# A change to a kernel

A Trainium2 kernel in raw Bass for eight cores. Each change is traced through the code before it is run; then its result is given, and at the end why.

## The inputs

From the reference program:

~~~python
kernel_name = 'mk_xattn_ffn_d2_seqx_r8_9bd6ae'
~~~

The reference program's inputs, by name, type and shape, before any split over the cores:

~~~text
x: float32 [16, 256, 128]
ctx_1024: float32 [16, 1601, 128]
mask_BxSxS2_ik1: int32 [16, 256, 1601]
mask_BxS_ik0: int32 [16, 256]
L0_xattn_Wq: float32 [16, 128, 8]
L0_xattn_bq: float32 [16, 8]
L0_xattn_Wk: float32 [16, 128, 8]
L0_xattn_bk: float32 [16, 8]
L0_xattn_Wv: float32 [16, 128, 8]
L0_xattn_bv: float32 [16, 8]
L0_xattn_Wo: float32 [128, 128]
L0_xattn_bo: float32 [128]
L0_ffn_gate_w: float32 [128, 4]
L0_ffn_gate_b: float32 [4]
L0_ffn_dp_w1: float32 [128, 64]
L0_ffn_dp_b1: float32 [64]
L0_ffn_dp_w2: float32 [64, 1]
L0_ffn_dp_b2: float32 [1]
L0_ffn_ew1: float32 [4, 128, 256]
L0_ffn_eb1: float32 [4, 256]
L0_ffn_ew2: float32 [4, 256, 128]
L0_ffn_eb2: float32 [4, 128]
L1_xattn_Wq: float32 [128, 1024]
L1_xattn_Wkv: float32 [128, 2048]
L1_xattn_Wout: float32 [1024, 128]
L1_xattn_bout: float32 [128]
L1_ffn_Wr: float32 [128, 16]
L1_ffn_Wg: float32 [16, 128, 64]
L1_ffn_Wu: float32 [16, 128, 64]
L1_ffn_Wd: float32 [16, 64, 128]
L1_ffn_Sg: float32 [128, 128]
L1_ffn_Su: float32 [128, 128]
L1_ffn_Sd: float32 [128, 128]
~~~

## The kernel

This version passes the check below. Parts that the changes do not touch are left out, as marked.

~~~python
from contextlib import ExitStack
import numpy as np
import concourse.bass as bass
from concourse import mybir
F32 = mybir.dt.float32
F16 = mybir.dt.float16
BF16 = mybir.dt.bfloat16
I32 = mybir.dt.int32
ALU = mybir.AluOpType
ACT = mybir.ActivationFunctionType
AX = mybir.AxisListType
P = 128
BANK = 512
# ... lines 14 to 28 left out
class Jobs:
# ... lines 30 to 34 left out
    def bank(self, job):
        return self.place[job] % self.banks
    def filled(self, job):
        return self.place[job] + 1
# ... lines 39 to 54 left out
def keep_warm(nc, bank, rows, columns, n):
    for _ in range(n):
        nc.tensor.matmul(bank, rows, columns, start=True, stop=True)
class Layernorm:
    def __init__(self, nc, ctx, sh, tag, split, turned=None, xn=None, x16=None):
        self.nc, self.sh, self.split, self.x16, self.whole = nc, sh, split, x16, x16 is None
# ... lines 61 to 76 left out
        self.s_out = ctx.enter_context(nc.semaphore(f"{tag}_xnT_ready"))
    def vector(self, dve):
        nc, sh = self.nc, self.sh
# ... lines 80 to 89 left out
    def vector_out(self, dve):
        nc, sh = self.nc, self.sh
# ... lines 92 to 95 left out
        if self.whole:
            dve.wait_ge(self.s_turned, 1)
            nc.vector.tensor_copy(sh.xnT[:, :], self.turned).then_inc(self.s_out, 1)
# ... lines 99 to 108 left out
    def scalar_out(self, act):
        if self.split:
            act.wait_ge(self.s_turned, 1)
            self.nc.scalar.activation(self.x16[0][:, :], self.turned, ACT.Copy).then_inc(self.s_hi, 1)
def cross_attention_0(nc, sh, a, B, SQ):
    ctx_in, mask_in = a["ctx_1024"], a["mask_BxSxS2_ik1"]
    Wq, bq, Wk, bk, Wv, bv, Wo, bo = (a["L0_xattn_" + n] for n in ("Wq", "bq", "Wk", "bk", "Wv", "bv", "Wo", "bo"))
    SK = ctx_in.shape[1]
    H, D, DK = Wq.shape
    G, HG, CP = 4, 4, 4
    KT = tiles(SK)
    NT = len(KT)
    CH = tiles(SK, BANK)
    NC = len(CH)
    U = G * NT
    UNITS = B * U
    QT = SQ // P
    TT = sh.TT
    assert HG * CP * DK == P and H == G * HG and H * DK == P and QT == 2 and B == 2
    INNER = a["L1_xattn_Wq"].shape[1]
    TB = BANK // P
    SLOTS, SCORES, LAG, PV_LAG, AHEAD = 5, 5, 2, 4, 2
    W = HG * DK
    K0_PLACED = tuple((c,) for c in range(NC))
    lead_in = [("ctxT", 0, 0), ("bias",), ("k", 0, 0), ("q", 0, 0), ("mask", 0, 0), ("ctxT", 0, 1)]
# ... lines 134 to 152 left out
    order = lead_in + [j for u in range(UNITS) for j in at[u]] + [("y", B - 1)]
    jobs = Jobs([(j, "act" if j[:2] == ("ctxT", 0) and j[2] else "dve") for j in order], 2)
# ... lines 155 to 162 left out
    with ExitStack() as ctx:
        def sb(name, shape, dt=F32):
            return ctx.enter_context(nc.sbuf_tensor("a0_" + name, shape, dt))
        def ps(name, shape, dt=F32):
            return ctx.enter_context(nc.psum_tensor("a0_" + name, shape, dt))
        def sem(name):
            return ctx.enter_context(nc.semaphore("a0_" + name))
# ... lines 170 to 205 left out
        score = [ps(f"score{i}", [P, HG // 2, SQ]) for i in range(SCORES)]
        attn_acc = ps("attn_acc", [P, 2, SQ])
        bank = [ps(f"bank{i}", [P, BANK]) for i in range(2)]
# ... lines 209 to 228 left out
        s_filled = sem("bank_filled")
        s_emptied = {"dve": sem("bank_emptied_dve"), "act": sem("bank_emptied_act")}
# ... lines 231 to 239 left out
        s_pv = sem("pv_done")
# ... lines 241 to 245 left out
        def wait_emptied(eng, job):
            who, count = jobs.emptied(job)
            eng.wait_ge(s_emptied[who], count)
# ... lines 249 to 267 left out
        late.append((sh.b_out1[:, :], all_partitions(a["L1_xattn_bout"], D)))
        late.append((mask1_i[:, :], a["mask_BxS_ik0"].rearrange("b (q p) -> p (b q)", p=P)))
        @block.sync
        def _(sp):
            WHOLE = SK // P
            def load_ctx(b):
                sp.dma_start(ctx_rows[:, 0:TB, :], ctx_in[b, 0:BANK, :].rearrange("(t p) d -> p t d", p=P)).then_inc(s_ctx_head, 16)
            def load_ctx_rest(b):
                sp.dma_start(ctx_rows[:, TB:WHOLE, :],
                             ctx_in[b, BANK:WHOLE * P, :].rearrange("(t p) d -> p t d", p=P)).then_inc(s_ctx, 16)
# ... lines 278 to 293 left out
            load_mask(0, slice(0, BANK), s_mask_head)
# ... lines 295 to 298 left out
            load_mask(0, slice(BANK, SK), s_mask)
            for n, chunks in enumerate(K0_PLACED):
# ... lines 301 to 306 left out
                if n == len(K0_PLACED) - 2:
                    sp.wait_ge(s_filled, jobs.filled(("ctxT", 0, NC - 1)))
# ... lines 309 to 314 left out
            sp.wait_ge(s_fill, NC)
            load_mask(1, slice(0, BANK), s_mask_head)
            load_mask(1, slice(BANK, SK), s_mask)
# ... lines 318 to 320 left out
            wait_emptied(sp, ("k", 1, NC - 1))
# ... lines 322 to 332 left out
        def _(pool):
# ... lines 334 to 356 left out
            def scaled_v(n):
                b, u = divmod(n, U)
                g, t = divmod(u, NT)
                r, slot = KT[t][1], n % SLOTS
                if g == 0 and t % 4 == 0:
                    wait_emptied(pool, ("v", b, t // 4))
                if n >= SLOTS:
                    pool.wait_ge(s_pv, n - SLOTS + 1)
# ... lines 365 to 401 left out
            def split_ctx(b, c):
                w = slice(CH[c][0], CH[c][0] + CH[c][1])
                return halves([x[:, w] for x in sh.ctx16[b]], ctxT[b][:, w])
            def split_w1(pair, src, k):
                w = slice(k * BANK, (k + 1) * BANK)
# ... lines 407 to 423 left out
            for b in range(B):
                for c in range(NC):
# ... lines 426 to 428 left out
            for pair, src, scale in ((sh.wk1, wkv1_in[:, 0:INNER], True), (sh.wv1, wkv1_in[:, INNER:], False),
                                     (sh.wq1, wq1_in[:, :], True)):
                if scale:
                    preparations.append(scaled(src))
                for k in range(INNER // BANK):
                    preparations += split_w1(pair, src, k)
            assert len(preparations) <= U
            pool.wait_ge(s_const, 1)
            place_q(("q", 0, 0))
            pool.wait_ge(s_zero, SLOTS)
            for n in range(UNITS):
                b, u = divmod(n, U)
                scaled_v(n)
                for job in at[n + 1] if n + 1 < UNITS else []:
# ... lines 443 to 446 left out
                if n == U:
                    pool.wait_ge(s_late, 16 * len(late))
                    wait_emptied(pool, ("ctxT", B - 1, NC - 1))
                if 0 <= n - U < len(preparations):
                    preparations[n - U]()
        @block.tensor
        def _(pe):
            def project(b, groups):
                out = bank[jobs.bank(("y", b))]
                for g in groups:
                    pe.wait_ge(s_att, b * G + g + 1)
                    for q in range(QT):
                        mm = nc.tensor.matmul(out[:, q * P:(q + 1) * P], attn[:, g, q * P:(q + 1) * P],
                                              wo_T[:, g, :], start=(q == 0 and g == 0), stop=(g == G - 1),
                                              skip_group_check=True)
                return mm
            def job(j, groups_done=0):
                if jobs.free(j):
                    who, count = jobs.free(j)
                    pe.wait_ge(s_emptied[who], count)
                bk_ = bank[jobs.bank(j)]
                if j[0] == "ctxT":
                    _, b, c = j
                    pe.wait_ge(*((s_ctx, 16 * CTX_DMAS * (b + 1)) if c else (s_ctx_head, 16 * (b + 1))))
                    for t in range(4 * c, min(4 * c + 4, NT)):
                        r = KT[t][1]
                        mm = nc.tensor.transpose(bk_[:, (t % 4) * P:(t % 4) * P + r], ctx_rows[0:r, t, :],
                                                 sh.ident[0:r, 0:r])
                elif j[0] == "mask":
                    _, b, c = j
                    turned = bk_[:, :].bitcast(BF16)
                    pe.wait_ge(s_fill, b * NC + c + 1)
                    for t in range(4 * c, min(4 * c + 4, NT)):
                        s0, r = KT[t]
                        for q in range(QT):
                            at_ = (t % 4) * SQ + q * P
                            mm = nc.tensor.transpose(turned[0:r, at_:at_ + P], fill[:, q, s0:s0 + r], sh.ident_bf[:, :])
                elif j[0] == "q":
                    _, b, g = j
                    pe.wait_ge(s_wq_rows, G)
                    pe.wait_ge(ln.s_out, 1)
                    mm = nc.tensor.matmul(bk_[:, 0:SQ], wq_rows[:, g, :, :].rearrange("d c w -> d (c w)"),
                                          sh.xnT[:, b * SQ:(b + 1) * SQ], start=True, stop=True)
                elif j[0] == "bias":
                    pe.wait_ge(s_bq, 1)
                    mm = nc.tensor.transpose(bk_[:, 0:G], bq_rows[:, :, :].rearrange("g c w -> g (c w)"), sh.ident[0:G, 0:G])
                elif j[0] == "k":
# ... lines 494 to 497 left out
                    mm = nc.tensor.matmul(bk_[:, 0:r], w_in[:, 1, :, :].rearrange("d h k -> d (h k)"),
                                          ctxT[b][:, s0:s0 + r], start=True, stop=True)
                elif j[0] == "v":
# ... lines 501 to 503 left out
                    for t in range(4 * c, min(4 * c + 4, NT)):
                        s0, r = KT[t]
                        mm = nc.tensor.matmul(bk_[0:r, (t % 4) * P:(t % 4 + 1) * P], ctxT[b][:, s0:s0 + r],
                                              w_in[:, 2, :, :].rearrange("p h k -> p (h k)"), start=True, stop=True)
                elif j[0] == "wo":
                    pe.wait_ge(s_wide, 1 + G)
                    for g in range(G):
                        mm = nc.tensor.transpose(bk_[:, g * P:(g + 1) * P],
                                                 wo_wide[:, g, :, :].rearrange("p h k -> p (h k)"), sh.ident[:, :])
                elif j[0] == "y":
                    _, b = j
                    wait_emptied(pe, ("wo",))
                    mm = project(b, range(groups_done, G))
                mm.then_inc(s_filled, 1)
            def scores(n):
                b, u = divmod(n, U)
                g, t = divmod(u, NT)
                s0, r = KT[t]
# ... lines 522 to 525 left out
                elif t == 0:
# ... lines 527 to 529 left out
                for half in range(2):
                    w = 2 * n + half
                    if w >= SCORES:
                        pe.wait_ge(s_exp, w - SCORES + 1)
                    o = score[w % SCORES][0:r, :, :]
                    nc.tensor.matmul(o, k_op[b][g][:, s0:s0 + r], q_op[b][g][:, 2 * half:2 * half + 2, :],
# ... lines 536 to 539 left out
            def pv(n):
                b, u = divmod(n, U)
                g, t = divmod(u, NT)
                r = KT[t][1]
                pe.wait_ge(s_vn, n + 1)
                if t == 0 and n:
                    pe.wait_ge(s_att, b * G + g)
                for i in range(HG):
                    mm = nc.tensor.matmul(attn_acc[32 * i:32 * i + 32, g % 2, :], vn[n % SLOTS][0:r, i, :],
                                          e[n % SLOTS][0:r, i, :], start=(t == 0), stop=(t == NT - 1))
                mm.then_inc(s_pv, 1)
            pe.wait_ge(s_id, 3)
            keep_warm(nc, attn_acc[:, 0, 0:P], sh.ident_bf[:, :], sh.ident_bf[:, :], 20)
            job(lead_in[0])
            keep_warm(nc, attn_acc[:, 0, 0:P], sh.ident_bf[:, :], sh.ident_bf[:, :], 8)
            ln.tensor(pe)
            for j in lead_in[1:]:
                job(j)
            keep_warm(nc, attn_acc[:, 0, 0:P], sh.ident_bf[:, :], sh.ident_bf[:, :], 22)
            for n in range(AHEAD):
                scores(n)
            for n in range(UNITS):
                if n >= AHEAD:
                    scores(n)
                for j in at[n]:
                    job(j)
                if n >= PV_LAG:
                    pv(n - PV_LAG)
            for n in range(UNITS - PV_LAG, UNITS):
                pv(n)
                if n == UNITS - PV_LAG:
                    who, count = jobs.free(("y", B - 1))
                    pe.wait_ge(s_emptied[who], count)
                    wait_emptied(pe, ("wo",))
                    project(B - 1, range(G - 1))
            keep_warm(nc, score[0][:, 0, 0:P], sh.ident_bf[:, :], sh.ident_bf[:, :], 10)
            job(("y", B - 1), groups_done=G - 1)
            keep_warm(nc, score[0][:, 0, 0:P], sh.ident_bf[:, :], sh.ident_bf[:, :], 16)
# ... lines 578 to 588 left out
        def _(act):
# ... lines 590 to 592 left out
            def empty(j):
                if j in hi_by["act"]:
                    act.wait_ge(s_filled, jobs.filled(j))
# ... lines 596 to 601 left out
                    nc.scalar.activation(high_part(j), bank[jobs.bank(j)][:, 0:N], ACT.Identity,
                                         bias=bias).then_inc(s_hi["act"], 1)
                elif jobs.emptied(j)[0] == "act":
                    s0, r = CH[j[2]]
                    act.wait_ge(s_filled, jobs.filled(j))
                    nc.scalar.activation(ctxT[j[1]][:, s0:s0 + r], bank[jobs.bank(j)][:, 0:r],
                                         ACT.Copy).then_inc(s_emptied["act"], 1)
            for j in lead_in:
                empty(j)
            for n in range(UNITS):
                for j in at[n - 1] if n else []:
                    empty(j)
                r = KT[n % U % NT][1]
                if n >= SLOTS:
                    act.wait_ge(s_pv, n - SLOTS + 1)
                for i in range(HG):
# ... lines 618 to 620 left out
                    ex = nc.scalar.activation(e[n % SLOTS][0:r, i, :], score[w % SCORES][0:r, i % 2, :], ACT.Exp,
                                              bias=neg_max[n % SLOTS][0:r, i:i + 1],
                                              accum_out=total[n % SLOTS][0:r, i:i + 1])
# ... lines 624 to 627 left out
        def _(dve):
# ... lines 629 to 633 left out
            def fill_chunk(b, c):
                s0, r = CH[c]
                dve.wait_ge(*((s_mask, 16 * (b + 1)) if c else (s_mask_head, 16 * (b + 1))))
                if b and c == 0:
                    dve.wait_ge(s_filled, jobs.filled(("mask", b - 1, NC - 1)))
                nc.vector.tensor_scalar(fill[:, :, s0:s0 + r], mask_i[:, :, s0:s0 + r], 0.0, MASK_FILL,
                                        ALU.is_equal, ALU.mult).then_inc(s_fill, 1)
            def empty(j):
                if jobs.emptied(j)[0] != "dve":
                    return
                bk_ = bank[jobs.bank(j)]
                dve.wait_ge(s_filled, jobs.filled(j))
                if j[0] == "ctxT":
                    s0, r = CH[j[2]]
                    ins = nc.vector.tensor_copy(ctxT[j[1]][:, s0:s0 + r], bk_[:, 0:r])
                elif j[0] == "mask":
                    _, b, c = j
                    turned = bk_[:, :].bitcast(BF16)
                    lo, hi_ = 4 * c, min(4 * c + 4, NT)
                    r = KT[hi_ - 1][1]
                    if b:
                        dve.wait_ge(s_score, 2 * ((b - 1) * U + NT * (G - 1) + hi_))
                    ins = nc.vector.tensor_copy(fillT[0:r, lo:hi_, :],
                                                turned[0:r, 0:(hi_ - lo) * SQ].rearrange("p (t q) -> p t q", q=SQ))
                elif j[0] == "v":
                    _, b, c = j
                    lo, hi_ = 4 * c, min(4 * c + 4, NT)
                    r = KT[hi_ - 1][1]
                    if b:
                        dve.wait_ge(s_vn, (b - 1) * U + NT * (G - 1) + hi_)
                    ins = nc.vector.tensor_tensor(v[0:r, lo:hi_, :], bk_[0:r, 0:(hi_ - lo) * P].rearrange("p (t d) -> p t d", d=P),
                                                  bv_all[0:r, :].unsqueeze(1).to_broadcast([r, hi_ - lo, P]), ALU.add)
                elif j[0] == "bias":
                    ins = nc.vector.tensor_copy(bq_cols[:, :], bk_[:, 0:G])
                elif j[0] in "qk":
                    bias, N = bias_of(j)
                    hi = high_part(j)
                    if j in hi_by["dve"]:
                        target_free(dve, j)
                        nc.vector.tensor_scalar(hi, bk_[:, 0:N], bias, None, ALU.add).then_inc(s_hi["dve"], 1)
                    wait_hi(dve, j)
                    def rest(dst, rows):
                        return nc.vector.scalar_tensor_tensor(out=dst, in0=bk_[rows, 0:N], scalar=bias[rows, :], in1=hi[rows, :],
# ... lines 677 to 682 left out
                elif j[0] == "wo":
                    ins = nc.vector.tensor_copy(wo_T[:, :, :], bk_[:, :].rearrange("p (g d) -> p g d", g=G))
                elif j[0] == "y":
                    ins = nc.vector.tensor_tensor(yb[:, :, :], bk_[:, 0:QT * P].rearrange("p (q d) -> p q d", q=QT),
                                                  bo_all[:, :].unsqueeze(1).to_broadcast([P, QT, P]), ALU.add)
                ins.then_inc(s_emptied["dve"], 1)
                if j[0] == "y":
                    add_to_resid(j)
            def add_to_resid(j):
                b = j[1]
                wait_emptied(dve, j)
                x = sh.resid[:, b * QT:(b + 1) * QT, :]
                nc.vector.tensor_tensor(x, x, yb[:, :, :], ALU.add).then_inc(s_y, 1)
                dve.wait_ge(s_y, b * (1 + QT) + 1)
                for q in range(b * QT, (b + 1) * QT):
                    nc.vector.bn_stats(sh.stats[:, q, :], sh.resid[:, q, :]).then_inc(s_y, 1)
            def maximum(n):
                r = KT[n % U % NT][1]
                for w in (2 * n, 2 * n + 1):
                    dve.wait_ge(s_score, w + 1)
                    nc.vector.tensor_reduce(neg_max[n % SLOTS][0:r, w % 2 * 2:w % 2 * 2 + 2],
                                            score[w % SCORES][0:r, :, :], AX.X, ALU.max,
                                            negate=True).then_inc(s_max, 1)
            def reciprocal(n):
                r, slot = KT[n % U % NT][1], n % SLOTS
                dve.wait_ge(s_exp, 2 * n + 2)
                if n >= SLOTS:
                    dve.wait_ge(s_vn, n - SLOTS + 1)
                nc.vector.reciprocal(recip[slot][0:r, :], total[slot][0:r, :]).then_inc(s_rec, 1)
            def copy_attn(bg):
                b, g = divmod(bg, G)
                dve.wait_ge(s_pv, (bg + 1) * NT)
                if b:
                    dve.wait_ge(s_filled, jobs.filled(("y", b - 1)))
# ... lines 717 to 720 left out
            empty(lead_in[0])
            ln.vector_out(dve)
            empty(lead_in[1])
            fill_chunk(0, 0)
            for j in lead_in[2:]:
# ... lines 726 to 728 left out
            for n in range(UNITS):
# ... lines 730 to 739 left out
            for n in range(UNITS - LAG, UNITS):
# ... lines 741 to 743 left out
            dve.wait_ge(s_y, B * (1 + QT))
def moe_ffn_0(nc, sh):
    TT, DH = sh.TT, sh.DH
# ... lines 747 to 749 left out
    CH = tiles(sh.ctx16[0][0].shape[1], BANK)
    NC = len(CH)
    assert HC == 2 and TT * P == BANK and TT * (DH + E) <= BANK
    HBANKS, HIDS, YBANKS, VBANKS = 3, 4, 2, 2
    with ExitStack() as ctx:
        def sb(name, shape, dt=F32):
            return ctx.enter_context(nc.sbuf_tensor("f0_" + name, shape, dt))
        def ps(name):
            return ctx.enter_context(nc.psum_tensor("f0_" + name, [P, BANK], F32))
        def sem(name):
            return ctx.enter_context(nc.semaphore("f0_" + name))
        routed = sb("routed", [P, TT, DH + E])
        dp_prod = sb("dp_prod", [P, TT, DH])
# ... lines 763 to 771 left out
        hid = [sb(f"hid{i}", [P, BANK]) for i in range(HIDS)]
        hbank = [ps(f"hbank{i}") for i in range(HBANKS)]
        ybank = [ps(f"ybank{i}") for i in range(YBANKS)]
        rbank = ps("rbank")
        vbank = [ps(f"vbank{i}") for i in range(VBANKS)]
        early = [("k", c) for c in range(NC)] + [("v", t) for t in range(V_EARLY)]
# ... lines 778 to 797 left out
        def _(pe):
            def project(m):
# ... lines 800 to 804 left out
                for i, (x, y) in enumerate(PASSES):
                    if kind == "k":
                        s0, r = CH[n]
                        mm = nc.tensor.matmul(out[:, 0:r], sh.wk1[x][:, 0:P], sh.ctx16[0][y][:, s0:s0 + r],
                                              start=(i == 0), stop=(i == 2))
                    else:
                        mm = nc.tensor.matmul(out[:, :], sh.ctx16[0][x][:, n * P:(n + 1) * P], sh.wv1[y][:, 0:BANK],
                                              start=(i == 0), stop=(i == 2))
                mm.then_inc(s_vfilled, 1)
            def hidden(n):
                e, c = divmod(n, HC)
                if n == HBANKS - 1:
                    pe.wait_ge(ln.s_out, 1)
# ... lines 818 to 825 left out
            def router():
                pe.wait_ge(ln.s_out, 1)
                for t in range(TT):
                    mm = nc.tensor.matmul(rbank[:, t * (DH + E):(t + 1) * (DH + E)], sh.xnT[:, t * P:(t + 1) * P],
                                          sh.w_router0[:, :], start=True, stop=True)
                mm.then_inc(s_router, 1)
            def out(e):
# ... lines 833 to 835 left out
                nc.tensor.matmul(y[:, :], sh.ones[:, :], sh.b2_rows[:, e, :].unsqueeze(1).to_broadcast([3, TT, D]),
                                 start=True, stop=False, skip_group_check=True)
                for c in range(HC):
                    n = e * HC + c
                    pe.wait_ge(s_hid, n + 1)
                    for t in range(TT):
                        mm = nc.tensor.matmul(y[:, t * D:(t + 1) * D], hid[n % HIDS][:, t * P:(t + 1) * P],
                                              sh.w_e2[:, e, c, :], start=False, stop=(c == HC - 1),
                                              skip_group_check=True)
                mm.then_inc(s_y, 1)
            project(0)
            project(1)
            ln.tensor(pe)
            project(2)
# ... lines 850 to 853 left out
            project(3)
            project(4)
            for e in range(E):
# ... lines 857 to 859 left out
                for m in range(5 + 2 * e, min(7 + 2 * e, len(early))):
                    project(m)
# ... lines 862 to 864 left out
        def _(act):
            def copy_early(m):
                kind, n = early[m]
                act.wait_ge(s_vfilled, m + 1)
                if kind == "k":
                    s0, r = CH[n]
                    nc.scalar.activation(sh.k[0][0][:, s0:s0 + r], vbank[m % VBANKS][:, 0:r], ACT.Copy,
                                         scale=1.0 / W_SCALE).then_inc(s_khi, 1)
                else:
                    nc.scalar.activation(sh.v[:, n, 0:BANK], vbank[m % VBANKS][:, :], ACT.Copy).then_inc(s_v, 1)
# ... lines 875 to 906 left out
        def _(dve):
# ... lines 908 to 919 left out
            tt(routed[:, :, :], rbank[:, 0:TT * (DH + E)].rearrange("p (t r) -> p t r", t=TT),
               sh.b_router0[:, :].unsqueeze(1).to_broadcast([P, TT, DH + E]), ALU.add).then_inc(s_route, 1)
            dve.wait_ge(s_route, c.up())
            stt(out=dp_prod[:, :, :], in0=routed[:, :, 0:DH], scalar=0.0,
                in1=sh.w_dp2[:, :].unsqueeze(1).to_broadcast([P, TT, DH]), op0=ALU.max, op1=ALU.mult).then_inc(s_route, 1)
# ... lines 925 to 931 left out
            logits = routed[:, :, DH:]
# ... lines 933 to 991 left out
                nc.vector.bn_stats(sh.stats[:, t, :], sh.resid[:, t, :]).then_inc(s_stats, 1)
            dve.wait_ge(s_stats, TT)
def cross_attention_1(nc, sh, a, B, SQ):
    D, INNER = sh.wq1[0].shape
    TT = sh.TT
    DH = sh.DIM_HEAD
    HP = INNER // P
    SK = sh.ctx16[0][0].shape[1]
    KT = tiles(SK)
    NT = len(KT)
    CH = tiles(SK, BANK)
    NC = len(CH)
    QT = SQ // P
# ... lines 1005 to 1011 stand in the diff
    extra = {s: [] for s in range(STEPS)}
    v_left = [("v", 0, 0, t) for t in range(V_EARLY + 3, NT)]
    for n, j in enumerate(v_left):
        extra[n // 2].append(j)
    PER = U // 2
    for n, (b, half) in enumerate(((0, 1), (1, 0), (1, 1))):
        for t in range(NT):
            extra[2 + PER * n + PER * t // NT].append(("v", b, half, t))
    for n in range(1, PAIRS1):
        b, p = divmod(n, HP)
# ... lines 1022 to 1031 stand in the diff
            return pv + [("project", HP - 1, HP)]
        end = [("project", 0, HP - 1)] if s == UNITS else []
# ... lines 1034 to 1044 stand in the diff
        def sb(name, shape, dt=F32):
            return ctx.enter_context(nc.sbuf_tensor("a1_" + name, shape, dt))
        def ps(name, shape, dt=F32):
            return ctx.enter_context(nc.psum_tensor("a1_" + name, shape, dt))
        def sem(name):
            return ctx.enter_context(nc.semaphore("a1_" + name))
        qT = [sb(f"qT{i}", [P, QPAIRS, SQ], F16) for i in range(2)]
        kT, v = sh.k, sh.v
        k_in = [sb(f"k_in{i}", [P, BANK]) for i in range(2)]
        e = [sb(f"e{i}", [P, SK]) for i in range(SLOTS)]
        least2 = [sb(f"least2_{i}", [P, 2]) for i in range(SLOTS)]
        least = [sb(f"least{i}", [P, 1]) for i in range(SLOTS)]
        total = [sb(f"total{i}", [P, 1]) for i in range(SLOTS)]
        recip = [sb(f"recip{i}", [P, 1]) for i in range(SLOTS)]
        eT = [[sb(f"eT{k}_{i}", [P, NT, P]) for i in range(2)] for k in range(2)]
        outT = sb("outT", [P, HP, SQ])
        yb = sb("yb", [P, QT, D])
        F, PAIRS = sh.F, sh.PAIRS
        gu_pieces = [(i, k, min(TB, PAIRS + 1 - k)) for i in range(2) for k in range(0, PAIRS + 1, TB)]
        w_gu_in = [x[:, 0:2 * BANK].bitcast(F32).rearrange("d (n f) -> d n f", f=P) for x in sh.ctx_space[0]]
# ... lines 1065 to 1071 stand in the diff
        s_filled = sem("bank_filled")
        s_emptied = {who: sem("bank_emptied_by_" + who) for who in ("act", "dve")}
        s_khi = sem("k_hi_ready")
        s_k = sem("k_parts_ready")
        s_qhi = sem("q_hi_ready")
        s_score = sem("score_halves_ready")
        s_sub = sem("score_halves_taken")
        s_least = sem("least_ready")
# ... lines 1080 to 1087 stand in the diff
        s_gu_in = [sem(f"gate_and_up_pieces_in_{i}") for i in range(2)]
        s_split = sem("gate_and_up_pieces_split")
        s_prep = sem("second_expert_weights_prepared")
        block = ctx.enter_context(nc.Block())
        def unit(d):
            b, r = divmod(d, U)
            return b, r // QT, r % QT
        def taken(i, half):
            return score[:, 2 * BANK * i:2 * BANK * i + (SK - 2 * BANK if half else 2 * BANK)]
        def wait_emptied(eng, job):
            who, count = jobs.emptied(job)
            eng.wait_ge(s_emptied[who], count)
        late = [(sh.w_router1[:, :], a["L1_ffn_Wr"])]
        late.append((sh.w_d[:, 0:PAIRS, :], a["L1_ffn_Wd"].rearrange("(n i) f d -> (i f) n d", i=2)))
        late.append((sh.w_d[:, PAIRS, :], a["L1_ffn_Sd"]))
        @block.sync
        def _(sp):
            with nc.allow_non_contiguous_dma(reason="narrow weights, once"):
                for dst, src in late:
                    sp.dma_start(dst, src).then_inc(s_late, 16)
                sp.wait_ge(s_filled, CTX_USED)
                for m, (i, k, n) in enumerate(gu_pieces):
                    if m >= 2:
                        sp.wait_ge(s_split, m - 1)
                    src = a["L1_ffn_" + ("Sg", "Su")[i]]
                    if k < PAIRS:
                        src = a["L1_ffn_" + ("Wg", "Wu")[i]][2 * k:2 * (k + n)].rearrange("e d f -> d e f")
                        sp.dma_start(w_gu_in[m % 2].rearrange("d n (i f) -> d (n i) f", f=F), src).then_inc(s_gu_in[m % 2], 16)
                    else:
                        sp.dma_start(w_gu_in[m % 2][:, 0, :], src).then_inc(s_gu_in[m % 2], 16)
            sp.wait_ge(s_late, 16 * len(late))
        @block.tensor
        def _(pe):
# ... lines 1121 to 1127 stand in the diff
                return mm
            def job(j):
                if jobs.free(j):
                    who, count = jobs.free(j)
                    pe.wait_ge(s_emptied[who], count)
                bk_ = bank[jobs.bank(j)]
                if j[0] == "q":
                    _, b, p = j
                    for n, (x, y) in enumerate(PASSES):
                        mm = nc.tensor.matmul(bk_[:, 0:SQ], sh.wq1[x][:, p * P:(p + 1) * P],
                                              x16[y][:, b * SQ:(b + 1) * SQ], start=(n == 0), stop=(n == 2))
                elif j[0] == "k":
                    _, b, p, c = j
                    s0, r = CH[c]
                    for n, (x, y) in enumerate(PASSES):
                        mm = nc.tensor.matmul(bk_[:, 0:r], sh.wk1[x][:, p * P:(p + 1) * P],
                                              sh.ctx16[b][y][:, s0:s0 + r], start=(n == 0), stop=(n == 2))
                elif j[0] == "v":
                    _, b, half, t = j
                    s0, r = KT[t]
                    w = slice(half * BANK, (half + 1) * BANK)
                    for i, (x, y) in enumerate(PASSES):
                        mm = nc.tensor.matmul(bk_[0:r, :], sh.ctx16[b][x][:, s0:s0 + r], sh.wv1[y][:, w],
                                              start=(i == 0), stop=(i == 2))
                elif j[0] == "t":
                    _, d, i, c = j
                    pe.wait_ge(s_norm, 2 * d + i + 1)
                    for t in range(4 * c, min(4 * c + 4, NT)):
# ... lines 1156 to 1161 stand in the diff
            def scores(d, half):
                b, p, q = unit(d)
                n = b * HP + p
                if half == q == 0:
                    wait_emptied(pe, ("q", b, p))
                if q == 0 and n:
                    pe.wait_ge(s_k, k_jobs.index(("k", b, p, 2 * half + 1)) + 1)
                if d or half:
                    pe.wait_ge(s_sub, 4 * d + 2 * half)
                for s0, r in CH[2 * half:2 * half + 2]:
                    for m, (x, y) in enumerate(PASSES):
                        for i in range(2):
                            rows = slice(DH * i, DH * (i + 1))
                            at = s0 - 2 * BANK * half
# ... lines 1176 to 1197 stand in the diff
                mm = project(B - 1, range(lo, hi), score)
                if hi == HP:
                    mm.then_inc(s_last, 1)
# ... lines 1201 to 1216 stand in the diff
            r = KT[hi - 1][1]
            return (eT[d % 2][i][0:r, lo:hi, :],
                    bank[jobs.bank(j)][0:r, 0:(hi - lo) * P].rearrange("p (t q) -> p t q", q=P))
        @block.scalar
        def _(act):
            ln.scalar(act)
            ln.scalar_out(act)
            def q_high(j):
                _, b, p = j
                n = b * HP + p
                act.wait_ge(s_filled, jobs.filled(j))
                if n >= QPAIRS:
                    act.wait_ge(s_score, 2 * QT * (n - QPAIRS + 1))
                nc.scalar.activation(qT[0][:, n % QPAIRS, :], bank[jobs.bank(j)][:, 0:SQ], ACT.Copy,
                                     scale=-1.0 / W_SCALE).then_inc(s_qhi, 1)
            def copy_k(j):
                m, r = k_jobs.index(j), CH[j[3]][1]
                act.wait_ge(s_filled, jobs.filled(j))
                if m >= 2:
                    act.wait_ge(s_k, m - 1)
                nc.scalar.activation(k_in[m % 2][:, 0:r], bank[jobs.bank(j)][:, 0:r], ACT.Copy,
                                     scale=1.0 / W_SCALE).then_inc(s_emptied["act"], 1)
# ... lines 1239 to 1245 stand in the diff
                u = 2 * d + i
                act.wait_ge(s_least, u + 1)
                x = e[u % SLOTS][:, :]
                nc.scalar.activation(x, x, ACT.Exp, bias=least[u % SLOTS][:, 0:1], scale=-SCORE_SCALE,
# ... lines 1250 to 1265 stand in the diff
                    elif j[0] == "k":
                        copy_k(j)
                    elif j[0] == "t" and emptier(j) == "act":
                        copy_turned(j)
# ... lines 1270 to 1276 stand in the diff
            done = Steps()
            def split_k(j):
                _, b, p, c = j
                m, n = k_jobs.index(j), b * HP + p
                s0, r = CH[c]
                wait_emptied(pool, j)
                if n >= K_RING:
                    pool.wait_ge(s_score, 2 * QT * (n - K_RING + 1))
                src = k_in[m % 2][:, 0:r]
                hi, lo = (x[:, s0:s0 + r] for x in kT[n % K_RING])
                nc.gpsimd.tensor_scalar(hi, src, 1.0, 1.0, ALU.mult, ALU.mult).then_inc(s_khi, 1)
                pool.wait_ge(s_khi, m + 1)
                nc.gpsimd.tensor_tensor(lo, src, hi, ALU.subtract).then_inc(s_k, 1)
# ... lines 1290 to 1307 left out
            def order_rows():
                E = sh.order.shape[1]
                for x in range(E):
                    nc.gpsimd.memset(sh.order[:, x:x + 1], float(E - x)).then_inc(s_prep, 1)
                    done.up()
            preparations = [select_rows(j) for j in range(TT)] + [order_rows]
            PREPARED_FROM = U
            preparations += [split_gu(m) for m in range(len(gu_pieces))]
            assert PREPARED_FROM + len(preparations) <= UNITS
            nc.gpsimd.tensor_scalar(sh.ident16[:, :], sh.ident[:, :], 1.0, 1.0, ALU.mult, ALU.mult).then_inc(s_prep, 1)
            done.up()
            for s in range(UNITS + 1):
                for u in (2 * s - 2, 2 * s - 1) if s else ():
                    pool.wait_ge(s_rec, u + 1)
                    x = e[u % SLOTS][:, :]
                    nc.gpsimd.tensor_scalar(x, x, recip[u % SLOTS][:, 0:1], 1.0, ALU.mult, ALU.mult).then_inc(s_norm, 1)
                for j in steps[s]:
# ... lines 1325 to 1328 left out
        @block.vector
        def _(dve):
            def empty(j):
                dve.wait_ge(s_filled, jobs.filled(j))
                bk_ = bank[jobs.bank(j)]
                if j[0] == "y":
                    add_to_resid(j[1], bk_)
                elif j[0] == "q":
                    n = j[1] * HP + j[2]
                    dve.wait_ge(s_qhi, n + 1)
                    hi, lo = (x[:, n % QPAIRS, :] for x in qT)
                    nc.vector.scalar_tensor_tensor(out=lo, in0=bk_[:, 0:SQ], scalar=-1.0 / W_SCALE, in1=hi,
                                                   op0=ALU.mult, op1=ALU.subtract).then_inc(s_emptied["dve"], 1)
# ... lines 1342 to 1353 stand in the diff
                nc.vector.tensor_tensor(yb[:, :, :], projected[:, 0:QT * D].rearrange("p (q d) -> p q d", q=QT),
                                        sh.b_out1[:, :].unsqueeze(1).to_broadcast([P, QT, D]),
                                        ALU.add).then_inc(s_emptied["dve"], 1)
                by_dve = [j for j in order if emptier(j) == "dve"]
                dve.wait_ge(s_emptied["dve"], jobs.emptied(("y", b))[1] if b < B - 1 else len(by_dve) + 1)
                x = sh.resid[:, b * QT:(b + 1) * QT, :]
                nc.vector.tensor_tensor(x, x, yb[:, :, :], ALU.add).then_inc(s_y, 1)
                dve.wait_ge(s_y, b * (1 + QT) + 1)
                for q in range(b * QT, (b + 1) * QT):
                    nc.vector.bn_stats(sh.stats[:, q, :], sh.resid[:, q, :]).then_inc(s_y, 1)
            def take(d, i, half):
                b, _, q = unit(d)
                u = 2 * d + i
                if i == 0:
                    dve.wait_ge(s_score, 2 * d + half + 1)
                if half == 0 and d >= 2:
                    dve.wait_ge(s_filled, jobs.filled(("t", d - 2, i, NC - 1)))
                w = slice(0, 2 * BANK) if half == 0 else slice(2 * BANK, SK)
                nc.vector.tensor_scalar(e[u % SLOTS][:, w], taken(i, half), sh.mask_fill[:, b * QT + q:b * QT + q + 1], None,
                                        ALU.add, ALU.min, accum_out=least2[u % SLOTS][:, half:half + 1]).then_inc(s_sub, 1)
            def least_of(d, i):
                dve.wait_ge(s_sub, 4 * d + 3 + i)
                u = 2 * d + i
                x = least2[u % SLOTS]
                nc.vector.tensor_scalar(least[u % SLOTS][:, :], x[:, 0:1], x[:, 1:2], SCORE_SCALE,
                                        ALU.min, ALU.mult).then_inc(s_least, 1)
            def reciprocal(u):
                dve.wait_ge(s_exp, u + 1)
                nc.vector.reciprocal(recip[u % SLOTS][:, :], total[u % SLOTS][:, :]).then_inc(s_rec, 1)
            ln.vector(dve)
            ln.vector_out(dve)
            for j in lead_in:
                if emptier(j) == "dve":
                    empty(j)
            for s, todo in enumerate(steps):
                for j in todo:
                    if j[0] == "scores":
                        for i in range(2):
                            take(s, i, j[2])
                            if j[2]:
                                least_of(s, i)
# ... lines 1395 to 1401 stand in the diff
            dve.wait_ge(s_y, B * (1 + QT))
def moe_ffn_1(nc, sh, out):
    TT, E, F = sh.TT, sh.order.shape[1], sh.F
    D = sh.w_gu[0].shape[0]
    N = sh.PAIRS + 1
    RING, TOP = 2, 2
    LAST = 2
    AHEAD = 3
    WIDE, HIDS = 4, 3
    assert 2 * F == P and TT * 2 * E == P and TT * P == BANK
    with ExitStack() as ctx:
        def sb(name, shape, dt=F32):
            return ctx.enter_context(nc.sbuf_tensor("f1_" + name, shape, dt))
        def ps(name):
            return ctx.enter_context(nc.psum_tensor("f1_" + name, [P, BANK], F32))
        def sem(name):
            return ctx.enter_context(nc.semaphore("f1_" + name))
# ... lines 1419 to 1426 left out
        silu = [sb(f"silu{i}", [P, BANK]) for i in range(RING)]
        gated = [sb(f"gated{i}", [P, BANK]) for i in range(WIDE)]
        hid = [[sb(f"hid{i}_{k}", [P, BANK], F16) for k in range(2)] for i in range(HIDS)]
        w_d = [sb(f"w_d{k}", [P, N, D], F16) for k in range(2)]
        total = sb("total", [P, TT, D])
        gbank = [ps(f"gbank{i}") for i in range(RING)]
        ubank = [ps(f"ubank{i}") for i in range(RING)]
        cbank = [ps(f"cbank{i}") for i in range(RING)]
        ybank = ps("ybank")
# ... lines 1436 to 1475 left out
        def _(pe):
# ... lines 1477 to 1487 left out
            def router():
                pe.wait_ge(ln.s_out, 1)
# ... lines 1490 to 1508 left out
            def down(n):
                if n == 0:
                    pe.wait_ge(s_wd, 2)
                for i, (x, w) in enumerate(((0, 0), (0, 1), (1, 0))):
                    if i != 1:
                        pe.wait_ge(*((s_lo, n + 1) if x else (s_hi, n + 1)))
                    for t in range(TT):
                        mm = nc.tensor.matmul(ybank[:, t * D:(t + 1) * D], hid[n % HIDS][x][:, t * P:(t + 1) * P],
                                              w_d[w][:, slot(n), :], start=(n == t == i == 0),
                                              stop=(n == N - 1 and i == 2), skip_group_check=True)
                mm.then_inc(s_down, 1)
            keep_warm(nc, ybank[:, :], sh.w_gu[0][:, 0, 0, :], sh.w_gu[0][:, 0, 0:BANK // P, :], 6)
            ln.tensor(pe)
            keep_warm(nc, ybank[:, :], sh.w_gu[0][:, 0, 0, :], sh.w_gu[0][:, 0, 0:BANK // P, :], 4)
# ... lines 1523 to 1538 left out
        def _(act):
# ... lines 1540 to 1548 left out
            def high(n):
# ... lines 1550 to 1552 left out
                nc.scalar.activation(hid[n % HIDS][0][:, :], gated[n % WIDE][:, :], ACT.Copy).then_inc(s_hi, 1)
# ... lines 1554 to 1563 left out
        def _(dve):
# ... lines 1565 to 1590 left out
            lower_first = sh.order[:, :].unsqueeze(1).to_broadcast([P, TT, E])
# ... lines 1592 to 1638 left out
def program(nc, a, out):
    B, SQ, D = a["x"].shape
    SK = a["ctx_1024"].shape[1]
    TT = B * SQ // P
    E0, _, HE = a["L0_ffn_ew1"].shape
    DH = a["L0_ffn_dp_w1"].shape[1]
    INNER = a["L1_xattn_Wq"].shape[1]
    E1, _, F = a["L1_ffn_Wg"].shape
    with ExitStack() as ctx:
        def sb(name, shape, dt=F32):
            return ctx.enter_context(nc.sbuf_tensor(name, shape, dt))
        sh = Shared()
        sh.TT, sh.DH, sh.F, sh.PAIRS, sh.DIM_HEAD = TT, DH, F, E1 * F // P, 64
        sh.resid = sb("resid", [P, TT, D])
        sh.xnT = sb("xnT", [D, B * SQ])
        sh.stats = sb("stats", [P, TT, 6])
        sh.ident = sb("ident", [P, P])
        sh.unused, sh.tables_brought = sb("unused", [P, 16]), 0
        sh.ident_bf = sb("ident_bf", [P, P], BF16)
        sh.ctx_space = [[sb(f"ctx16_{b}_{i}", [D, SK + SK % 2], F16) for i in range(2)] for b in range(B)]
        sh.ctx16 = [[x[:, 0:SK] for x in pair] for pair in sh.ctx_space]
        sh.wq1, sh.wk1, sh.wv1 = ([sb(f"{x}_{i}", [D, INNER], F16) for i in range(2)] for x in ("wq1", "wk1", "wv1"))
        sh.w_out1 = sb("w_out1", [P, INNER // P, D])
        sh.b_out1 = sb("b_out1", [P, D])
        sh.mask_fill = sb("mask_fill", [P, TT])
        with ExitStack() as first:
            def sb0(name, shape, dt=F32):
                return first.enter_context(nc.sbuf_tensor(name, shape, dt))
# ... lines 1667 to 1671 left out
            sh.w_router0 = sb0("w_router0", [D, DH + E0])
            sh.b_router0 = sb0("b_router0", [P, DH + E0])
            sh.w_dp2 = sb0("w_dp2", [P, DH])
# ... lines 1675 to 1684 left out
        sh.w_gu = [sb(f"w_gu{i}", [D, 2, sh.PAIRS + 1, P], F16) for i in range(2)]
        sh.w_d = sb("w_d", [P, sh.PAIRS + 1, D])
        sh.w_router1 = sb("w_router1", [D, E1])
        sh.select = sb("select", [P, TT, E1, F], F16)
        sh.order = sb("order", [P, E1])
        sh.ident16 = sb("ident16", [P, P], F16)
# ... lines 1691 to 1710 left out
~~~

## The check

Each version is built for the chip and then run in the instruction-level simulator with its race detector on. The run must end, and the outputs must be finite and agree with the reference within bounds. A version can fail by a data race, a semaphore race, a deadlock, NaN or inf, wrong values, a read of memory that it has not written, or a refusal by the build. The simulator fills memory that was never written with NaN and refuses most reads of bytes that still belong to an earlier tile.

## Change 1, to the kernel above

~~~diff
--- before.py
+++ after.py
@@ -1005,7 +1005,7 @@
     U = HP * QT
     UNITS = B * U
     PAIRS1 = B * HP
-    SLOTS, BANKS, QPAIRS = 4, 3, 4
+    SLOTS, BANKS, QPAIRS = 4, 4, 4
     TB = BANK // P
     assert 2 * DH == P and B == 2 and QT == 2 and INNER == 2 * BANK and NC == 4 and HP == 8 and K_RING == 4
     STEPS = UNITS + 2
@@ -1022,10 +1022,10 @@
         extra[max(0, QT * n - 3)].append(("q", b, p))
         for c in range(NC):
             extra[0 if n == 1 else QT * n - 3 + c // 2].append(("k", b, p, c))
-    extra[U + 2].append(("y", 0))
+    extra[U + 1].append(("y", 0))
     def step(s):
         first, second = ([("t", s - 1, i, c) for c in range(NC)] if 1 <= s <= UNITS else [] for i in range(2))
-        pv = [("pv", s - 2, t) for t in range(NT)] if s >= 2 else []
+        pv = [("pv", s - 2)] if s >= 2 else []
         half = [[("scores", s, k)] if s < UNITS else [] for k in range(2)]
         v, k, other = ([j for j in extra[s] if j[0] in kind] for kind in ("v", "k", "qy"))
         if s == UNITS + 1:
@@ -1034,11 +1034,11 @@
         return [*half[0], *pv, *v, *k, *other, *half[1], *first, *second, *end]
     steps = [step(s) for s in range(STEPS)]
     lead_in = [("v", 0, 0, V_EARLY), ("v", 0, 0, V_EARLY + 1), ("q", 0, 0), ("v", 0, 0, V_EARLY + 2)]
-    order = lead_in + [j for todo in steps for j in todo if j[0] in ("t", "v", "k", "q", "y")]
+    order = lead_in + [j for todo in steps for j in todo if j[0] in ("t", "v", "k", "q", "pv", "y")]
     def emptier(j):
         if j[0] == "t":
-            return "dve" if j[2:] in ((0, 2), (1, 1), (1, 3)) else "act"
-        return "act" if j[0] == "k" else "dve"
+            return "dve" if j[2:] in ((0, 3), (1, 0), (1, 2)) else "act"
+        return "act" if j[0] in ("k", "pv") else "dve"
     jobs = Jobs([(j, emptier(j)) for j in order], BANKS)
     q_jobs, k_jobs = ([j for j in order if j[0] == kind] for kind in "qk")
     with ExitStack() as ctx:
@@ -1065,7 +1065,6 @@
         CTX_USED = max(jobs.filled(("v", 0, 1, NT - 1)), jobs.filled(("k", 0, HP - 1, NC - 1)))
         score = ps("score", [P, NC * BANK])
         bank = [ps(f"bank{i}", [P, BANK]) for i in range(BANKS)]
-        out_acc = ps("out_acc", [P, BANK])
         x16 = [sh.xnT[:, :].bitcast(F16)[:, i * B * SQ:(i + 1) * B * SQ] for i in range(2)]
         ln = Layernorm(nc, ctx, sh, "ln2", split=True, x16=x16, turned=score[:, 0:BANK],
                        xn=outT[:, 0:TT * P // SQ, :].rearrange("p h q -> p (h q)").rearrange("p (t d) -> p t d", t=TT))
@@ -1080,8 +1079,6 @@
         s_exp = sem("exp_done")
         s_rec = sem("recip_ready")
         s_norm = sem("weights_normalised")
-        s_pv = sem("pv_done")
-        s_out = sem("outT_ready")
         s_last = sem("last_projection_filled")
         s_y = sem("resid_steps")
         s_late = sem("second_expert_weights_in")
@@ -1121,7 +1118,7 @@
             def project(b, pairs, out):
                 for p in pairs:
                     for q in range(QT):
-                        pe.wait_ge(s_out, U * b + QT * p + q + 1)
+                        wait_emptied(pe, ("pv", U * b + QT * p + q))
                         mm = nc.tensor.matmul(out[:, q * P:(q + 1) * P], outT[:, p, q * P:(q + 1) * P],
                                               sh.w_out1[:, p, :], start=(p == 0 and q == 0), stop=(p == HP - 1),
                                               skip_group_check=True)
@@ -1156,6 +1153,19 @@
                         s0, r = KT[t]
                         mm = nc.tensor.transpose(bk_[0:r, (t % 4) * P:(t % 4 + 1) * P],
                                                  e[(2 * d + i) % SLOTS][:, s0:s0 + r], sh.ident[:, :])
+                elif j[0] == "pv":
+                    _, d = j
+                    b, p, q = unit(d)
+                    wait_emptied(pe, ("t", d, 1, NC - 2))
+                    wait_emptied(pe, ("t", d, 1, NC - 1))
+                    wait_emptied(pe, ("v", b, p // (HP // 2), NT - 1))
+                    for t in range(NT):
+                        r = KT[t][1]
+                        for i in range(2):
+                            h = 2 * p + i
+                            mm = nc.tensor.matmul(bk_[DH * i:DH * (i + 1), 0:P], v[0:r, t, h * DH:(h + 1) * DH],
+                                                  eT[d % 2][i][0:r, t, :], start=(t == 0), stop=(t == NT - 1),
+                                                  skip_group_check=True)
                 elif j[0] == "y":
                     mm = project(j[1], range(HP), bk_)
                 mm.then_inc(s_filled, 1)
@@ -1176,22 +1186,6 @@
                             mm = nc.tensor.matmul(taken(i, half)[:, at:at + r], qT[x][rows, n % QPAIRS, q * P:(q + 1) * P],
                                                   kT[n % K_RING][y][rows, s0:s0 + r], start=(m == 0), stop=(m == 2))
                 mm.then_inc(s_score, 1)
-            def pv(d, t):
-                b, p, q = unit(d)
-                if t == 0:
-                    if d:
-                        pe.wait_ge(s_out, d)
-                    wait_emptied(pe, ("t", d, 1, NC - 2))
-                    wait_emptied(pe, ("t", d, 1, NC - 1))
-                    wait_emptied(pe, ("v", b, p // (HP // 2), NT - 1))
-                r = KT[t][1]
-                for i in range(2):
-                    h = 2 * p + i
-                    mm = nc.tensor.matmul(out_acc[DH * i:DH * (i + 1), 0:P], v[0:r, t, h * DH:(h + 1) * DH],
-                                          eT[d % 2][i][0:r, t, :], start=(t == 0), stop=(t == NT - 1),
-                                          skip_group_check=True)
-                if t == NT - 1:
-                    mm.then_inc(s_pv, 1)
             def project_last(lo, hi):
                 if lo == 0:
                     pe.wait_ge(s_sub, 4 * UNITS)
@@ -1201,16 +1195,16 @@
             for j in lead_in[:2]:
                 job(j)
             ln.tensor(pe)
-            keep_warm(nc, out_acc[:, :], sh.wv1[0][:, 0:P], sh.ctx16[0][0][:, 0:BANK], 6)
+            keep_warm(nc, score[:, 2 * BANK:3 * BANK], sh.wv1[0][:, 0:P], sh.ctx16[0][0][:, 0:BANK], 6)
             pe.wait_ge(ln.s_lo, 1)
             for j in lead_in[2:]:
                 job(j)
             for todo in steps:
                 for j in todo:
-                    if j[0] in ("t", "v", "k", "q", "y"):
+                    if j[0] in ("scores", "project"):
+                        {"scores": scores, "project": project_last}[j[0]](*j[1:])
+                    else:
                         job(j)
-                    else:
-                        {"scores": scores, "pv": pv, "project": project_last}[j[0]](*j[1:])
         def turned(j):
             _, d, i, c = j
             lo, hi = 4 * c, min(4 * c + 4, NT)
@@ -1239,7 +1233,7 @@
             def copy_turned(j):
                 act.wait_ge(s_filled, jobs.filled(j))
                 if j[1] >= 2:
-                    act.wait_ge(s_pv, j[1] - 1)
+                    act.wait_ge(s_filled, jobs.filled(("pv", j[1] - 2)))
                 dst, src = turned(j)
                 nc.scalar.activation(dst, src, ACT.Copy).then_inc(s_emptied["act"], 1)
             def exp(d, i):
@@ -1250,16 +1244,17 @@
                                      accum_out=total[u % SLOTS][:, 0:1]).then_inc(s_exp, 1)
             def copy_out(d):
                 b, p, q = unit(d)
-                act.wait_ge(s_pv, d + 1)
+                act.wait_ge(s_filled, jobs.filled(("pv", d)))
                 if b:
                     act.wait_ge(s_filled, jobs.filled(("y", b - 1)))
-                nc.scalar.activation(outT[:, p, q * P:(q + 1) * P], out_acc[:, 0:P], ACT.Copy).then_inc(s_out, 1)
+                nc.scalar.activation(outT[:, p, q * P:(q + 1) * P], bank[jobs.bank(("pv", d))][:, 0:P],
+                                     ACT.Copy).then_inc(s_emptied["act"], 1)
             for j in lead_in:
                 if j[0] == "q":
                     q_high(j)
             for s, todo in enumerate(steps):
                 for j in todo:
-                    if j[0] == "pv" and j[2] == NT - 1 and s <= UNITS:
+                    if j[0] == "pv":
                         copy_out(j[1])
                     elif j[0] == "q":
                         q_high(j)
@@ -1270,7 +1265,6 @@
                 if s < UNITS:
                     exp(s, 0)
                     exp(s, 1)
-            copy_out(UNITS - 1)
             bring_table(nc, sh, ACT.Sqrt)
         @block.gpsimd
         def _(pool):
@@ -1342,12 +1336,12 @@
                 elif j[0] == "v":
                     _, b, half, t = j
                     if b:
-                        dve.wait_ge(s_pv, U // 2 * (half + 1))
+                        dve.wait_ge(s_filled, jobs.filled(("pv", U // 2 * (half + 1) - 1)))
                     r = KT[t][1]
                     nc.vector.tensor_copy(v[0:r, t, half * BANK:(half + 1) * BANK], bk_[0:r, :]).then_inc(s_emptied["dve"], 1)
                 else:
                     if j[1] >= 2:
-                        dve.wait_ge(s_pv, j[1] - 1)
+                        dve.wait_ge(s_filled, jobs.filled(("pv", j[1] - 2)))
                     dst, src = turned(j)
                     nc.vector.tensor_copy(dst, src).then_inc(s_emptied["dve"], 1)
             def add_to_resid(b, projected):
@@ -1395,7 +1389,7 @@
                     if j == todo[0] and 1 <= s <= UNITS:
                         reciprocal(2 * s - 2)
                         reciprocal(2 * s - 1)
-                    if j[0] in "tvqy" and emptier(j) == "dve":
+                    if j[0] in ("t", "v", "q", "y") and emptier(j) == "dve":
                         empty(j)
             dve.wait_ge(s_last, 1)
             add_to_resid(B - 1, score)
~~~

### Trace

1. Hunks in order.
 - `BANKS` goes 3 to 4, so the job ring gains a PSUM bank.
 - `y` moves from `extra[U+2]` to `extra[U+1]`. `pv` becomes one step item per unit instead of NT items.
 - `order` gains `pv`. `emptier` gives `pv` to "act", and the DVE share of `t` becomes (0,3),(1,0),(1,2).
 - `out_acc`, `s_pv` and `s_out` go.
 - `project` waits on emptied `pv`. `job` gains a `pv` branch and the function `pv` goes.
 - `keep_warm` writes score columns 1024 to 1535. PE dispatch changes.
 - `copy_turned`, `copy_out`, and the DVE `v` and `t` branches wait on `s_filled`. The trailing `copy_out(UNITS-1)` goes, and the DVE filter is a tuple.

2. PSUM space: `score` is [128, 4*512] fp32, 4 banks. Four ring banks make 8, where the old split was 4+3+1. The Trainium skill gives 8 banks of 2 KiB per partition, so it fits exactly, with `turned=score[:, 0:BANK]` passed into the layernorm.

3. Do the semaphore counts still match execution order? `s_filled` is incremented once per `job` call by `mm.then_inc(s_filled, 1)`, and the new branch sets `mm`. PE walks `lead_in` then `steps`, and only "scores" and "project" bypass `job`; `order` lists the same sequence. `filled` is place+1, and PE matmuls complete in program order according to the Trainium skill. The count holds.

4. `s_emptied["act"]`: ACT walks the same `steps` and increments in `copy_out`, `copy_k` and `copy_turned`, one per act-owned job in `todo` order. `q_high` increments `s_qhi` only. At step 33 the todo is `pv + [("project", ...)]`, and the loop now calls `copy_out(31)` because the condition `s <= UNITS` is gone. Were the trailing call still there, unit 31 would be copied twice; it is removed, so the count is exact. On DVE, `by_dve` excludes `pv`, and the last projection's wait `len(by_dve) + 1` still means every dve job plus the final `yb` add.

5. Does `pv(d)` wait for all eight turned pieces? Act pieces are (0,0),(0,1),(0,2),(1,1),(1,3); DVE pieces are (0,3),(1,0),(1,2). The waits name (1,2), the last on DVE, and (1,3), the last on ACT. Both counts are cumulative on one engine, so each covers its earlier pieces. Had the old split stayed, the same pair would also have named one from each engine. No piece escapes.

6. Ring by hand. At step 2, PE does scores(2,0), then pv(0). The four jobs before pv(0) are t(0,1,0..3), so its bank was last used by t(0,1,0), which DVE empties; `jobs.free` supplies that wait in the generic `job` head (the body of `Jobs` is partly left out, but is parameterised by `banks`). ACT's `copy_out(0)` waits `filled(("pv",0))` and reads `bank[jobs.bank(("pv", d))]`. The job four places later waits for that act count. This replaces the old wait `s_out >= d`, and no PE write can meet the ACT read in one bank.

7. Accumulation: for each t, i=0 writes partitions 0–63 and i=1 writes 64–127, with `start=(t == 0)` for both. A start clears bits only in the bank × quadrants written, so the two groups are in disjoint quadrants. All 2 * NT matmuls run consecutively in one bank with no other job between, and the final matmul signals.

8. Deadlock through pv's other waits: `("v", b, p // 4, NT-1)`. With PER=8, v(0,1,·) lies in steps 2..9, and pv(8) is at step 10. v(1,0,·) lies in 10..17, pv(16) at 18. v(1,1,·) lies in 18..25, pv(24) at 26. For pv(0) the wait stands before step 2's v items in PE order, exactly where the former t==0 call stood; `V_EARLY` is not printed, but that requirement has not moved. In reverse, DVE's v(1,0,·) waits for pv(7), at step 9, before 10; v(1,1,·) waits for pv(15), at step 17, before 18.

9. `y` at step 17: does it use anything later? Step order is scores half 0, pv(15), v, k, q/y. `project(0, range(8), bk_)` waits emptied pv(0..15). pv(15) has just been issued, and ACT's first item in step 17 is `copy_out(15)`, with b=0 and no y wait. ACT reaches it after exp(16), which needs the DVE work of step 16, already fed by scores(16,1). `copy_out(16)` at step 18 waits `filled(("y", 0))`, issued at step 17. Under the old placement this y would follow pv(16) in its step; the new one keeps it ahead of every b=1 overwrite of `outT`.

10. Could an ACT/DVE/PE cycle form in a middle step, say 10? PE: scores(10,0), pv(8), v(1,0,0), k, q, scores(10,1), then eight t. DVE: takes half 0, reciprocals (exp(9) ended ACT's step 9), v, q, takes half 1, then its t pieces. ACT: copy_out(8), copy_k, q_high, its t pieces, exp(10). Pool normalises units of step 9 before its k splits, after the reciprocals. Each list runs in the same `todo` order and each wait refers to an earlier item, so nothing points forward.

11. WAR on `eT`: t(d) overwrites `eT[d%2]` last read by pv(d-2). The wait `filled(("pv", j[1]-2))` appears on both ACT and DVE, and pv(d-2) runs at step d, t(d) at d+1. `outT` doubles as layernorm `xn`; copy_out(0) follows pv filled, which PE issued after `ln.tensor`. Closed by `s_filled`.

12. Does the new `keep_warm` collide with the layernorm's readers? It writes score bank 2, while `turned` is bank 0, so DVE or ACT reading bank 0 is in another bank. scores(0,0) later overwrites bank 2 with m==0 start, on the same engine in order. Its 512-column output fits one bank.

13. The tail: step 32 has todo[0] = ("pv",30), unique, so `j == todo[0]` still fires both reciprocals once. Project pairs 0..6 wait to pv(29), emptied at step 31, plus `s_sub` 128. Step 33 runs pv(31), then project pair 7 waiting for pv(30) and pv(31), supplied by ACT in its loop. `s_last` then releases DVE.

14. `CTX_USED` is recomputed from `jobs.filled`, so the reload of `ctx_space[0]` still follows k(0,7,3) at step 12. The unprinted Pool lines belong to preparations and step dispatch.

15. Weighing: no failing interleaving was found. The riskiest new access is ACT's read of the `pv` ring bank against later ring writers, closed by `pe.wait_ge(s_emptied[who], count)` in `job`; the moved `y` is closed by pv(15) preceding it and `copy_out(16)` waiting for it. The remaining risk is in unprinted lines. The forecast is that the version passes.

Verdict before the run: it passes the check (chance of passing: 90 in 100).

### Result

The version passed the check. It also gave the right result on a Trainium2 chip.

## Why change 1 passed

A near version deadlocked:

~~~text
DeadlockException: Deadlock detected!
simulate(): machine quiescent with 20 timeline(s) still parked — deadlock:
  core 0 I-4222: parked on SemWait { wait: SyncWait { sync_type: semaphore, id: 195, ant_name: Some("a1_gate_and_up_pieces_split"), wait_mode: sem_ge_imm, wait_value: Some(1), wait_reg: None }, receive_overhead_ns: 0 }
  core 0 I-6311: parked on SemWait { wait: SyncWait { sync_type: semaphore, id: 179, ant_name: Some("a1_bank_emptied_by_act"), wait_mode: sem_ge_imm, wait_value: Some(140), wait_reg: None }, receive_overhead_ns: 29 }
[cut]
~~~

From that version to this one:

~~~diff
--- before.py
+++ after.py
@@ -1023,5 +1023,5 @@
         for c in range(NC):
             extra[0 if n == 1 else QT * n - 3 + c // 2].append(("k", b, p, c))
-    extra[U + 2].append(("y", 0))
+    extra[U + 1].append(("y", 0))
     def step(s):
         first, second = ([("t", s - 1, i, c) for c in range(NC)] if 1 <= s <= UNITS else [] for i in range(2))
~~~

The break point was where `("y", 0)` sits relative to `copy_out(16)`, which waits for `filled(("y", 0))` because `if b:` holds from unit 16. `pv(16)` now lies in the shared ring of 4 banks, emptied by ACT. In the near version, the ring jobs of step 18 on PE up to y are pv(16), v, v, `k(1,2,2)`, `k(1,2,3)`, y (2n + c//2 = 21 gives n = 10; NT of 13 to 16 gives two v). `k(1,2,3)`, four places after pv(16), reuses its bank and waits for ACT. ACT is held in `copy_out(16)` until y, which PE issues after that k: a cycle.

The message fits the count. Before pv(16), ACT empties 17×5 = 85 t, 16 pv and 36 + 2 = 38 k, 139 in all, so `bank_emptied_by_act` at 140 is pv(16). The message does not name the engine, but in the printed code only PE waits for a `pv` job's count. The parked `s_split` waiter is likely a consequence.

`extra[U + 1].append(("y", 0))` issues y in step 17, and of the pv jobs y needs only pv(0) to pv(15), whose `copy_out` has no y wait.

The earlier kernel kept step 18 safe: pv had its own `out_acc`, and with 3 banks `k(1,2,3)` and y reused v banks, emptied by DVE, and `k(1,2,2)` reused the bank of t(16,1,3), which DVE emptied in step 17. The rule comes from the code; the message confirms it.

The trace in hindsight. The forecast was right. Step 9 decided it: it placed y before pv(16) and found `copy_out(15)` free of any y wait, so no ACT wait points past a later PE job. Step 10 lists its example wrongly: q jobs fall at `max(0, QT * n - 3)`, which is step 0 or an odd step, so step 10 has no q, and it has two v jobs, v(1,0,0) and v(1,0,1). Its conclusion does not depend on either. Step 9 did not count ring places, so it did not show that the old placement closes a cycle through `k(1,2,3)`. Its remark that the old placement would follow pv(16) is correct.

Steps 6, 8 and 14 rested partly on left-out lines (`Jobs`, `V_EARLY`, Pool dispatch). The pass settles their doubts in the simulator, and the chip's right result agrees.

To carry over. When an accumulator moves into a shared bank ring, count the jobs between its fill and any job its emptying engine waits for before it empties that bank; if one reuses that bank, or needs work that engine does only after that wait, before the awaited job is issued, the queues deadlock.
